# Tail of the edge loop: splitting the last group's gather, scores, exponentials, messages and sums into two parts, with a shorter finishing lag and earlier register loads

A Trainium2 kernel in raw Bass, reviewed for correctness before it was run.

## The reference

~~~python
import numpy as np
import jax
import jax.numpy as jnp
def _softmax(x, axis=-1):
    return jax.nn.softmax(x, axis=axis)
def _gelu(x):
    return jax.nn.gelu(x, approximate=True)
def _silu(x):
    return jax.nn.silu(x)
def _sigmoid(x):
    return jax.nn.sigmoid(x)
def _layernorm(x, axis=-1, eps=1e-05):
    m = jnp.mean(x, axis=axis, keepdims=True)
    v = jnp.var(x, axis=axis, keepdims=True)
    return (x - m) / jnp.sqrt(v + eps)
def _scatter_add(tgt, idx, src, axis=0):
    return tgt.at[idx].add(src)
def _segment_sum(src, seg, n):
    return jax.ops.segment_sum(src, seg, n)
kernel_name = 'mk_gnn_resnorm_d1_gnn_r8_db2771'
def setup_inputs(seed: int=0):
    np.random.seed(seed)
    _w = jnp.asarray
    def _rec_inputs():
        import jax
        import jax.numpy as jnp
        _gk = jax.random.key(seed)
        x = -0.000202 + 1 * jax.random.normal(jax.random.fold_in(_gk, 1), (6250, 128), jnp.float32)
        _s = jax.random.randint(jax.random.fold_in(_gk, 2), (100000,), 0, 6250, jnp.int32)
        _d = jax.random.randint(jax.random.fold_in(_gk, 3), (100000,), 0, 6250, jnp.int32)
        _loop = jnp.arange(6250, dtype=jnp.int32)
        src = jnp.concatenate([_s, _d, _loop])
        dst = jnp.concatenate([_d, _s, _loop])
        _o = jnp.argsort(dst, stable=True)
        src = src[_o]
        dst = dst[_o]
        edge_attr_128 = -6.47781e-05 + 0.999943 * jax.random.normal(jax.random.fold_in(_gk, 11), (206250, 128), jnp.float32)
        return (x, src, dst, edge_attr_128)
    x, src, dst, edge_attr_128 = _rec_inputs()
    def _L0_gnn_setup():
        import jax, jax.numpy as jnp
        import numpy as np
        N_NODES = 6250
        N_EDGES = 200000
        DIM_H = 128
        N_HEADS = 8
        OUT_DIM = DIM_H // N_HEADS
        key = jax.random.key(seed)
        ks = jax.random.split(key, 7)
        scale = 1.0 / np.sqrt(DIM_H)
        return {'h': jax.random.normal(ks[0], (N_NODES, DIM_H), dtype=jnp.float32), 'edge_attr': jax.random.normal(ks[1], (N_EDGES, DIM_H), dtype=jnp.float32), 'WQ': jax.random.normal(ks[2], (DIM_H, DIM_H), dtype=jnp.float32) * scale, 'WK': jax.random.normal(ks[3], (DIM_H, DIM_H), dtype=jnp.float32) * scale, 'WV': jax.random.normal(ks[4], (DIM_H, DIM_H), dtype=jnp.float32) * scale, 'WE': jax.random.normal(ks[5], (DIM_H, DIM_H), dtype=jnp.float32) * scale, 'edge_index': jax.random.randint(ks[6], (2, N_EDGES), 0, N_NODES, dtype=jnp.int64)}
    _L0_gnn_all = _L0_gnn_setup()
    _L0_gnn_in = {k: v for k, v in _L0_gnn_all.items() if k in ('WQ', 'WK', 'WV', 'WE')}
    del _L0_gnn_all
    return {'x': x, 'src': src, 'dst': dst, 'edge_attr_128': edge_attr_128, 'L0_gnn_WQ': _L0_gnn_in['WQ'], 'L0_gnn_WK': _L0_gnn_in['WK'], 'L0_gnn_WV': _L0_gnn_in['WV'], 'L0_gnn_WE': _L0_gnn_in['WE']}
def reference(x, src, dst, edge_attr_128, L0_gnn_WQ, L0_gnn_WK, L0_gnn_WV, L0_gnn_WE):
    import jax
    import jax.numpy as jnp
    def _L0_gnn_ref(h, edge_attr, WQ, WK, WV, WE, edge_index):
        import jax, jax.numpy as jnp
        import numpy as np
        N_NODES = 6250
        N_EDGES = 200000
        DIM_H = 128
        N_HEADS = 8
        OUT_DIM = DIM_H // N_HEADS
        N = h.shape[0]
        H, D = (N_HEADS, OUT_DIM)
        Qh = (h @ WQ).reshape(N, H, D)
        Kh = (h @ WK).reshape(N, H, D)
        Vh = (h @ WV).reshape(N, H, D)
        Eh = (edge_attr @ WE).reshape(-1, H, D)
        src, dst = (edge_index[0], edge_index[1])
        inv_sqrt_d = 1.0 / np.sqrt(D).astype(np.float32)
        score = jnp.einsum('ehd,ehd,ehd->eh', Kh[src], Qh[dst], Eh) * inv_sqrt_d
        score = jnp.exp(jnp.clip(score, -5.0, 5.0))
        msg = Vh[src] * score[:, :, None]
        wV = jax.ops.segment_sum(msg, dst, num_segments=N)
        Z = jax.ops.segment_sum(score, dst, num_segments=N)
        h_out = wV / (Z[:, :, None] + 1e-06)
        return h_out.reshape(N, H * D)
    edge_index = jnp.stack([src, dst])
    x = _layernorm(x + _L0_gnn_ref(x, edge_attr_128, L0_gnn_WQ, L0_gnn_WK, L0_gnn_WV, L0_gnn_WE, edge_index), axis=-1)
    return x
_drawn_inputs = setup_inputs
def setup_inputs(seed=0):
    import zlib
    import numpy as np
    out = dict(_drawn_inputs(seed))
    spreads = {}
    factors = {}
    for name, (base, spread) in spreads.items():
        noise = np.random.default_rng([zlib.crc32(name.encode()), seed]).standard_normal(out[name].shape)
        drawn = base * np.exp(spread * noise) if base else spread * noise
        out[name] = jnp.asarray(drawn.astype(out[name].dtype))
    for name, factor in factors.items():
        out[name] = (out[name] * factor).astype(out[name].dtype)
    return out
~~~

## The kernel before

This version passed the check below.

Parts that the change does not touch are left out, as marked.

~~~python
from contextlib import ExitStack
import concourse.bass as bass
from concourse import mybir
P = 128
F32 = mybir.dt.float32
BF16 = mybir.dt.bfloat16
I32 = mybir.dt.int32
U32 = mybir.dt.uint32
ALU = mybir.AluOpType
ACT = mybir.ActivationFunctionType
AX = mybir.AxisListType
HEADS = 8
TURN = 8
RINGS = 20
EARLY_GROUPS = 8
PROJECT_AT = (0, 1, 3, 4, 6, 7, 9, 10)
ZERO_AT = (2, 5, 8, 11)
NEAR = 42
PARTS = 3
QROWS = 4
FEATS = 4
KV_STAGES = 4
Q_STAGES = 3
HOTS = 4
MSGS = 2
XBUFS = 4
ATTRS = 4
LAG = 5
NEAREST, FURTHEST, SETTLED, FALL = 3, 18, 125, 7
BIG = 1.0e6
HALF_WINDOW, BASE, STRAYS, FIRST, OPEN = range(5)
COLUMN = (1, 0, 1)
REPEATED_EDGE = 1000.0
SCORE_LIMIT = 5.0
Z_EPS = 1e-6
LN_EPS = 1e-5
ROOT_GUESS = 0x5f3759df
NEWTON_STEPS = 3
def past(g, n):
    return g >= n if isinstance(g, int) else True
def graph_attention_layernorm(nc, x, src, dst, edge_attr, wq, wk, wv, we, out):
    n_nodes, dim = x.shape
    n_edges = src.shape[0]
    TILES = 4
    GROUP = TILES * P
    G = -(-n_edges // GROUP)
    REPEATED = G * GROUP - n_edges
    GC = -(-G // P)
    LAST_ROW = (G - 1) % P
    WIN = -(-n_nodes // P)
    LAST_NODES = n_nodes - (WIN - 1) * P
    DH = dim // HEADS
    MW = dim + HEADS
    SCALE = float(DH) ** -0.5
    assert dim == P and SCALE == 0.25
    CW = 4
    CH = -(-WIN // CW)
    HALF = P // 2
    B_LAST = G // TURN
    EARLY = B_LAST - LAG
    LATE = WIN - EARLY
    RES_WIN = -(-(WIN - 1) // TURN)
    STAGES = 10 + 3 * NEWTON_STEPS
# ... lines 64 to 66 left out
    CHX = CH + EARLY_GROUPS
    ZERO_WIN = -(-WIN // len(ZERO_AT))
# ... lines 69 to 74 left out
    kv_table = nc.dram_tensor("kv_table", [n_nodes, 2 * dim], F32).ap()
    q_table = nc.dram_tensor("q_table", [n_nodes + 1, PARTS * dim], BF16).ap()
    q_rows = q_table.rearrange("n (k d) -> (n k) d", d=dim)
    near_table = nc.dram_tensor("near_table", [GC * P, 3, GROUP], BF16).ap()
    with ExitStack() as ctx:
        def sb(name, shape, dt=F32):
            return ctx.enter_context(nc.sbuf_tensor(name, shape, dt))
        def pb(name, shape):
            return ctx.enter_context(nc.psum_tensor(name, shape, F32))
        def sem(name):
            return ctx.enter_context(nc.semaphore(name))
# ... lines 86 to 138 left out
        SPARE = 5
# ... lines 140 to 186 left out
        q_sub = sem("q_sub")
        q_mid = sem("q_mid")
        q_lo = sem("q_lo")
        q_stored = [sem(f"q_stored{i}") for i in range(Q_STAGES)]
        x_pad = sem("x_pad")
        x_res_in = sem("x_res_in")
        count = sem("count")
        table_ok = sem("table_ok")
        idx_in = [sem(f"idx_in{i}") for i in range(4)]
        idx_first = sem("idx_first")
        idx_end = sem("idx_end")
        feats_in = [sem(f"feats_in{i}") for i in range(2)]
        q_in = [sem(f"q_in{i}") for i in range(QROWS)]
        attr_in = [sem(f"attr_in{i}") for i in range(ATTRS)]
        kv_in = [sem(f"kv_in{i}") for i in range(RINGS)]
        go = sem("go")
        attr_tr = sem("attr_tr")
        attrT_ok = sem("attrT_ok")
        e_mm = sem("e_mm")
        apart = sem("apart")
        hot_ok = sem("hot_ok")
        feat_mm = sem("feat_mm")
        hotT_ok = sem("hotT_ok")
        q_sel = sem("q_sel")
        ke = sem("ke")
        keq = sem("keq")
        dot = sem("dot")
        clip = sem("clip")
        exp_ok = sem("exp_ok")
        heads_ok = sem("heads_ok")
        msg_ok = sem("msg_ok")
        sums = sem("sums")
        added = sem("added")
        stray_go = sem("stray_go")
        s_idx = sem("s_idx")
# ... lines 222 to 231 left out
        s_hot = sem("s_hot")
        s_sums = sem("s_sums")
        s_added = sem("s_added")
        finish_go = sem("finish_go")
        finished = sem("finished")
        refinished = sem("refinished")
        x_again = sem("x_again")
        restored = sem("restored")
        stored = sem("stored")
        def load_row(engine, row, g, n, largest):
            _, values = nc.values_load_multi_w_load_instructions(
                table[0:1, row, bass.ds(g + COLUMN[row], n)], engines=(engine,), min_val=0, max_val=largest)
            return values
        def exp_scores(g):
            return psW[:, g % 2, GROUP // 2:GROUP // 2 + TILES * HEADS].rearrange("p (t h) -> p t h", h=HEADS)
        def per_head(ap):
            return ap.rearrange("p t (h d) -> p t h d", h=HEADS)
        block = ctx.enter_context(nc.Block())
        @block.sync
        def _(sp):
            def load_x(c):
                n = chunk_windows(c)
                if c < CH - 1:
                    if c >= XBUFS:
                        sp.wait_ge(x_tr, c - XBUFS + 1)
                    sp.dma_start(x_in[:, c % XBUFS, 0:n, :], x[c * CW * P:(c * CW + n) * P, :]
                                 .rearrange("(w p) d -> p w d", p=P)).then_inc(x_at[c % XBUFS], 16)
                else:
                    sp.wait_ge(x_zero, 1)
                    sp.dma_start(x_last[0:LAST_NODES, :], x[(WIN - 1) * P:n_nodes, :]).then_inc(x_at[c % XBUFS], 16)
            def load_indices(b):
                first, n = max(b * TURN, 2), min(TURN, G - 1 - b * TURN) - (2 if b == 0 else 0)
                sp.dma_start(src_idx[:, first:first + n, :], src[first * GROUP:(first + n) * GROUP]
                             .rearrange("(u p t) -> p u t", u=n, p=P).bitcast(U32)).then_inc(idx_in[b % 4], 16)
                if b == B_LAST:
                    sp.dma_start(src_idx[:, G - 1, :], src[n_edges - GROUP:n_edges]
                                 .rearrange("(p t) -> p t", p=P).bitcast(U32)).then_inc(idx_end, 16)
# ... lines 269 to 273 left out
            def load_near_q(g, base):
                if g >= QROWS:
                    sp.wait_ge(q_sel, g - QROWS + 1)
                sp.dma_start(q_near[:, g % QROWS, :], q_rows[bass.ds(base, P), :]).then_inc(q_in[g % QROWS], 16)
            def load_feats(k):
# ... lines 279 to 382 left out
            for w in range(EARLY - 2, EARLY):
                store_window(w)
            sp.wait_ge(table_ok, 1)
            sp.wait_ge(first_ok, 2)
            with sp.If(sp.value_load(table[0:1, STRAYS, G:G + 1], min_val=0, max_val=G) > 0):
                with sp.Fori(0, G) as g:
                    nth = sp.value_load(table[0:1, STRAYS, bass.ds(g, 1)], min_val=0, max_val=G)
                    nth_next = sp.value_load(table[0:1, STRAYS, bass.ds(g + 1, 1)], min_val=0, max_val=G)
                    with sp.If(nth_next > nth):
                        first = sp.value_load(table[0:1, FIRST, bass.ds(g, 1)], min_val=0, max_val=n_edges - GROUP)
                        sp.wait_ge(s_added, nth * WIN + 1)
                        sp.sem_inc(stray_go, 1)
                        sp.dma_start(src_idx[:, 0, :], src[bass.ds(first, GROUP)]
                                     .rearrange("(p t) -> p t", p=P).bitcast(U32)).then_inc(s_idx, 16)
                        sp.dma_start(dst_idx[:, :], dst[bass.ds(first, GROUP)]
                                     .rearrange("(p t) -> p t", p=P).bitcast(U32)).then_inc(s_idx, 16)
                        sp.dma_start(attr[:, 0, :, :], edge_attr[bass.ds(first, GROUP), :]
                                     .rearrange("(p t) d -> p t d", p=P)).then_inc(s_attr, 16)
            sp.wait_ge(finished, (EARLY + 1) * STAGES)
            sp.dma_start(out[EARLY * P:(WIN - 1) * P, :].rearrange("(w p) d -> p w d", p=P),
                         x_res[:, EARLY:WIN - 1, :]).then_inc(stored, 16)
            sp.dma_start(out[(WIN - 1) * P:n_nodes, :], x_res[0:LAST_NODES, WIN - 1, :]).then_inc(stored, 16)
            sp.wait_ge(stored, 16 * (EARLY + 2))
            with sp.If(sp.value_load(redo_cell, min_val=0, max_val=G) > 0):
                with sp.Fori(0, EARLY) as w:
                    sp.dma_start(window_rows(w), x[bass.ds(w * P, P), :]).then_inc(x_again, 16)
                    sp.wait_ge(refinished, w * STAGES + STAGES)
                    sp.sem_inc(stray_go, 1)
                    sp.dma_start(out[bass.ds(w * P, P), :], window_rows(w)).then_inc(restored, 16)
                sp.wait_ge(restored, 16 * EARLY)
        @block.gpsimd
        def _(pool):
            nc.gpsimd.memset(ident[:, :], 0.0).then_inc(id_zero, 1)
            pool.wait_ge(id_zero, 1)
            nc.gpsimd.affine_select(out=ident[:, :], in_=ident[:, :], compare_op=ALU.not_equal, fill=1.0, base=0,
                                    pattern=[[-1, P]], channel_multiplier=1).then_inc(const_ready, 1)
            nc.gpsimd.iota(third[:, :], [[0, 1]], base=0, channel_multiplier=43).then_inc(const_ready, 1)
            def count_up(out, base, n):
                return nc.gpsimd.iota(out, [[1, n]], base=base, channel_multiplier=0,
# ... lines 422 to 441 left out
            def follow_tensor(g, t):
# ... lines 443 to 446 left out
                if g < RINGS:
                    if g >= EARLY_GROUPS + 3:
                        pool.wait_ge(q_mm, min((TILES * (g - EARLY_GROUPS - 3) + t) // 3 + 1, CH))
                    return
                behind = min(FURTHEST, NEAREST + max(0, -(-(SETTLED - g) // FALL)))
                if t % 2 == 0:
                    pool.wait_ge(e_mm, g - behind + 1)
                else:
                    pool.wait_ge(attr_tr, g - behind + 2)
            def gather(g):
# ... lines 457 to 465 left out
                if g == G - 1:
                    pool.wait_ge(idx_end, 16)
                if g >= RINGS:
                    pool.wait_ge(msg_ok, g - RINGS + 1)
                if g == RINGS - SPARE:
                    pool.wait_ge(near_stored, 16)
                    pool.wait_ge(unturned, 1)
                for t in range(TILES):
                    follow_tensor(g, t)
                    if g < EARLY_GROUPS:
                        nc.gpsimd.indirect_dma_start(
                            out=kv[:, g, t, dim:2 * dim], out_offset=None, in_=x,
                            in_offset=bass.IndirectOffsetOnAxis(ap=src_idx[:, g, t:t + 1], axis=0))\
                            .then_inc(kv_in[g], 16)
                        continue
                    nc.gpsimd.indirect_dma_start(
                        out=kv[:, g % RINGS, t, :], out_offset=None, in_=kv_table,
                        in_offset=bass.IndirectOffsetOnAxis(ap=src_idx[:, g, t:t + 1], axis=0))\
                        .then_inc(kv_in[g % RINGS], 16)
            for g in range(G):
                gather(g)
            pool.wait_ge(table_ok, 1)
            with pool.If(pool.value_load(table[0:1, STRAYS, G:G + 1], min_val=0, max_val=G) > 0):
                with pool.Fori(0, G) as g:
                    nth = pool.value_load(table[0:1, STRAYS, bass.ds(g, 1)], min_val=0, max_val=G)
                    nth_next = pool.value_load(table[0:1, STRAYS, bass.ds(g + 1, 1)], min_val=0, max_val=G)
                    with pool.If(nth_next > nth):
                        pool.wait_ge(s_idx, nth * 32 + 32)
                        pool.sem_inc(go, 1)
                        for t in range(TILES):
                            nc.gpsimd.indirect_dma_start(
                                out=kv[:, 0, t, :], out_offset=None, in_=kv_table,
                                in_offset=bass.IndirectOffsetOnAxis(ap=src_idx[:, 0, t:t + 1], axis=0))\
                                .then_inc(s_kv, 16)
                            nc.gpsimd.indirect_dma_start(
                                out=kv[:, 1, t, 0:PARTS * dim // 2].bitcast(BF16), out_offset=None, in_=q_table,
                                in_offset=bass.IndirectOffsetOnAxis(ap=dst_idx[:, t:t + 1], axis=0))\
                                .then_inc(s_kv, 16)
        @block.tensor
        def _(pe):
# ... lines 506 to 520 left out
            def turn_nodes(c):
                if c < CH:
                    pe.wait_ge(x_at[c % XBUFS], 16 * (c // XBUFS + 1))
                else:
                    pe.wait_ge(kv_in[c - CH], TILES * 16)
                if c >= 2:
                    pe.wait_ge(xT_ok, c - 1)
# ... lines 528 to 534 left out
            def kv_products(c):
# ... lines 536 to 539 left out
                for i in range(0, n, 2):
                    if c >= 1:
                        pe.wait_ge(kv_odd if i else kv_even, odd_copies(c) if i else c)
                    for j in range(i, min(i + 2, n)):
                        nodesT = xT[:, (c * CW + j) * P:(c * CW + j + 1) * P] if c < CH \
# ... lines 545 to 590 left out
            def edge_products(g):
                pe.wait_ge(attrT_ok, g + 1)
                if g >= 2:
                    pe.wait_ge(ke, g - 1)
                for t in range(TILES):
                    last = nc.tensor.matmul(psE[:, g % 2, t * P:(t + 1) * P], attrT[:, g % 2, t * P:(t + 1) * P],
                                            w_e[:, :], start=True, stop=True)
                last.then_inc(e_mm, 1)
            def select_q(g):
                pe.wait_ge(q_in[g % QROWS], (g // QROWS + 1) * 16)
                pe.wait_ge(hotT_ok, g + 1)
                if g >= 2:
                    pe.wait_ge(keq, g - 1)
                for t in range(TILES):
                    last = nc.tensor.matmul(psQ[:, g % 2, t * P:(t + 1) * P], hotT[:, g % 2, t * P:(t + 1) * P],
                                            q_near[:, g % QROWS, :], start=True, stop=True)
                last.then_inc(q_sel, 1)
            def sum_messages(g):
                pe.wait_ge(hot_ok, g + 1)
                pe.wait_ge(heads_ok, g + 1)
                pe.wait_ge(msg_ok, g + 1)
                if g >= 2:
                    pe.wait_ge(added, g - 1)
                for t in range(TILES):
                    last = nc.tensor.matmul(psW[:, g % 2, 0:MW], hot[:, g % HOTS, t, :], msg[:, g % MSGS, t, :],
                                            start=(t == 0), stop=(t == TILES - 1))
                last.then_inc(sums, 1)
            def step(g):
                if g + 2 < G:
                    turn_attr(g + 2)
                    near_products(g + 2)
                if g + 1 < G:
                    edge_products(g + 1)
                    select_q(g + 1)
                if g >= 1:
                    sum_messages(g - 1)
            turn_attr(0)
            near_products(0)
            turn_attr(1)
            edge_products(0)
            near_products(1)
            select_q(0)
            for g in range(G):
                step(g)
            sum_messages(G - 1)
            pe.wait_ge(table_ok, 1)
            with pe.If(pe.value_load(table[0:1, STRAYS, G:G + 1], min_val=0, max_val=G) > 0):
                with pe.Fori(0, G) as g:
                    nth = pe.value_load(table[0:1, STRAYS, bass.ds(g, 1)], min_val=0, max_val=G)
                    nth_next = pe.value_load(table[0:1, STRAYS, bass.ds(g + 1, 1)], min_val=0, max_val=G)
                    with pe.If(nth_next > nth):
                        pe.wait_ge(s_attr, nth * 16 + 16)
                        for t in range(TILES):
                            last = nc.tensor.transpose(psT[:, t * P:(t + 1) * P], attr[:, 0, t, :], ident[:, :])
                        last.then_inc(s_tr, 1)
                        pe.wait_ge(s_attrT, nth + 1)
                        for t in range(TILES):
                            last = nc.tensor.matmul(psE[:, 0, t * P:(t + 1) * P], attrT[:, 0, t * P:(t + 1) * P],
                                                    w_e[:, :], start=True, stop=True)
                        last.then_inc(s_e, 1)
                        with pe.Fori(0, WIN) as w:
                            k = nth * WIN + w + 1
                            pe.wait_ge(s_msg, nth + 1)
# ... lines 654 to 659 left out
        def _(act):
# ... lines 661 to 680 left out
            def copy_kv(c):
# ... lines 682 to 684 left out
                to = kv_stage[:, c % KV_STAGES, 2:4, :] if c < CH else kv[:, c - CH, 2:4, :]
                nc.scalar.activation(to, psE[:, 1, :].rearrange("p (w d) -> p w d", w=2), ACT.Copy).then_inc(kv_odd, 1)
            def near_features(c):
                if c == 0:
# ... lines 689 to 694 left out
            def square_high(c):
                act.wait_ge(squared, c + 1)
                nc.scalar.activation(feat_rows[:, c, 1, :], turn_bank[c], ACT.Copy).then_inc(feat_hi, 1)
            def q_view(c, part):
                return q_stage[:, c % Q_STAGES, 0:chunk_windows(c), part, :]
            def first_part(c):
# ... lines 701 to 733 left out
            def mark(g):
                if g >= HOTS:
                    act.wait_ge(sums, g - HOTS + 1)
                for t in range(TILES):
                    last = nc.scalar.activation(hot[:, g % HOTS, t, :], iota[:, :], ACT.Abs, scale=-1.0,
                                                bias=local[:, t, g:g + 1])
                last.then_inc(apart, 1)
                act.wait_ge(apart, g + 1)
                slot = hot[:, g % HOTS, :, :]
                nc.scalar.activation(slot, slot, ACT.Relu, scale=-1.0, bias=one[:, 0:1]).then_inc(hot_ok, 1)
            def copy_attr(g):
                act.wait_ge(attr_tr, g + 1)
                if g >= 2:
                    act.wait_ge(e_mm, g - 1)
                nc.scalar.activation(attrT[:, g % 2, :], psT[:, :], ACT.Copy).then_inc(attrT_ok, 1)
            def mark_near(g):
                act.wait_ge(feat_mm, g + 1)
                if g >= 2:
                    act.wait_ge(q_sel, g - 1)
                nc.scalar.activation(hotT[:, g % 2, :], psF[:, :], ACT.Relu, bias=near_bias[:, 0:1]).then_inc(hotT_ok, 1)
            def exponentials(g):
                act.wait_ge(clip, g + 1)
                scores = clipped[:, :].rearrange("p (t h) -> p t h", h=HEADS)
                nc.scalar.activation(exp_scores(g), scores, ACT.Exp, scale=SCALE).then_inc(exp_ok, 1)
                if g >= MSGS:
                    act.wait_ge(sums, g - MSGS + 1)
                nc.scalar.activation(msg[:, g % MSGS, :, dim:MW], scores, ACT.Exp, scale=SCALE).then_inc(heads_ok, 1)
            def step(g):
                if g + 2 < G:
                    copy_attr(g + 2)
                    mark_near(g + 2)
                exponentials(g)
                if g + 2 < G:
                    mark(g + 2)
            act.wait_ge(const_ready, 3)
            act.wait_ge(bias_ok, 3)
            act.wait_ge(unturned, 1)
            act.wait_ge(w_in, 32)
            act.wait_ge(q_lo, CH)
            act.wait_ge(places_in, 48)
            for g in range(2):
                copy_attr(g)
                mark_near(g)
                mark(g)
            for g in range(G):
                step(g)
            act.wait_ge(table_ok, 1)
            with act.If(act.value_load(table[0:1, STRAYS, G:G + 1], min_val=0, max_val=G) > 0):
                with act.Fori(0, G) as g:
                    nth = act.value_load(table[0:1, STRAYS, bass.ds(g, 1)], min_val=0, max_val=G)
                    nth_next = act.value_load(table[0:1, STRAYS, bass.ds(g + 1, 1)], min_val=0, max_val=G)
                    with act.If(nth_next > nth):
                        act.wait_ge(s_tr, nth + 1)
                        nc.scalar.activation(attrT[:, 0, :], psT[:, :], ACT.Copy).then_inc(s_attrT, 1)
                        act.wait_ge(s_clip, nth + 1)
                        nc.scalar.activation(msg[:, 0, :, dim:MW], clipped[:, :].rearrange("p (t h) -> p t h", h=HEADS),
                                             ACT.Exp, scale=SCALE).then_inc(s_exp, 1)
        @block.vector
        def _(dve):
            nc.vector.memset(dst_rows[:, GC - 1, :], 0).then_inc(rows_zero, 1)
            nc.vector.memset(x_last[LAST_NODES // 32 * 32:P, :], 0.0).then_inc(x_zero, 1)
            nc.vector.memset(one[:, :], 1.0)
# ... lines 796 to 801 left out
            dve.wait_ge(bias_ok, 2)
            nc.vector.tensor_scalar(near_bias[:, :], near_bias[:, :], 1.0, None, ALU.add).then_inc(bias_ok, 1)
            def copy_kv(c):
                n = 1 if c == CH - 1 else 2
# ... lines 806 to 809 left out
                nc.vector.tensor_copy(to, psE[:, 0, 0:n * 2 * dim].rearrange("p (w d) -> p w d", w=n))\
                    .then_inc(kv_even, 1)
            def q_view(c, part):
                return q_stage[:, c % Q_STAGES, 0:chunk_windows(c), part, :]
            def rest_view(c):
# ... lines 815 to 828 left out
            def find_bases():
                dve.wait_ge(dst_in, 48)
                half_windows, bases = int_cols[:, :, HALF_WINDOW], int_cols[:, :, BASE]
                nc.vector.tensor_scalar(bases, dst_rows[:, :, 0], n_nodes - NEAR, None, ALU.min).then_inc(prep, 1)
                dve.wait_ge(prep, 1)
                nc.vector.tensor_scalar(half_windows, bases, 6, None, ALU.logical_shift_right)
# ... lines 835 to 855 left out
            def keep_places(c):
# ... lines 857 to 863 left out
                last.then_inc(prep, 1)
                nc.vector.tensor_reduce(far_col[:, c:c + 1], turn_bank[c], AX.X, ALU.max).then_inc(prep, 2)
                dve.wait_ge(repeated_ok, 1)
                dve.wait_ge(prep, 8)
                nc.vector.tensor_tensor(local_rows[:, c, :], local_rows[:, c, :], repeated, ALU.max).then_inc(prep, 1)
            def place_groups():
                half_windows, bases = int_cols[:, :, HALF_WINDOW], int_cols[:, :, BASE]
                nc.vector.tensor_scalar(half_windows, half_windows, 2 * (WIN - 1), None, ALU.min)
                nc.vector.tensor_scalar(bases, bases, float(PARTS), None, ALU.mult).then_inc(prep, 1)
                dve.wait_ge(prep, 10)
                nc.vector.tensor_copy(place_cols[:, :, 0:STRAYS], int_cols[:, :, :])
# ... lines 875 to 899 left out
            dve.wait_ge(turned, 2)
            nc.vector.tensor_copy(place_rows[:, :], psQ[0:3, 0, 0:G]).then_inc(places_ok, 1)
            dve.wait_ge(places_ok, 1)
            after_first(0)
            for c in range(CH):
# ... lines 905 to 907 left out
                if c in ZERO_AT:
                    i = ZERO_AT.index(c)
                    nc.vector.memset(acc[:, i * ZERO_WIN:min((i + 1) * ZERO_WIN, WIN), :], 0.0).then_inc(acc_zero, 1)
                if c in PROJECT_AT[1:]:
                    copy_kv(CH + PROJECT_AT.index(c) - 1)
# ... lines 913 to 915 left out
            def count_strays():
# ... lines 917 to 927 left out
                nc.vector.scalar_tensor_tensor(stray_row, table[0:1, OPEN, 1:G + 1], float(2 * EARLY), half_windows,
                                               ALU.min, ALU.is_gt).then_inc(count, 1)
                dve.wait_ge(count, 4)
                nc.vector.tensor_reduce(late[:, :], stray_row, AX.X, ALU.max).then_inc(count, 1)
                dve.wait_ge(count, 5)
                nc.vector.tensor_tensor(redo_cell, late[:, :], table[0:1, STRAYS, G:G + 1], ALU.max)\
                    .then_inc(table_ok, 1)
                dve.wait_ge(table_ok, 1)
            def scores(g, meanwhile):
                u = g % RINGS
                dve.wait_ge(e_mm, g + 1)
                if g < EARLY_GROUPS:
                    dve.wait_ge(kv_even, CH + g + 1)
                    dve.wait_ge(kv_odd, odd_copies(CH + g) + 1)
                else:
                    dve.wait_ge(kv_in[u], (g // RINGS + 1) * TILES * 16)
                tiles = prod[:, :].rearrange("p (t d) -> p t d", d=dim)
                nc.vector.tensor_tensor(tiles, kv[:, u, :, 0:dim],
                                        psE[:, g % 2, :].rearrange("p (t d) -> p t d", d=dim), ALU.mult).then_inc(ke, 1)
                meanwhile(0)
                dve.wait_ge(ke, g + 1)
                dve.wait_ge(q_sel, g + 1)
                nc.vector.tensor_tensor(prod[:, :], prod[:, :], psQ[:, g % 2, :], ALU.mult).then_inc(keq, 1)
                meanwhile(1)
                dve.wait_ge(keq, g + 1)
                if g >= 1:
                    dve.wait_ge(clip, g)
                nc.vector.tensor_reduce(score[:, :], prod[:, :].rearrange("p (a d) -> p a d", d=DH), AX.X, ALU.add)\
                    .then_inc(dot, 1)
                meanwhile(2)
                dve.wait_ge(dot, g + 1)
                if g >= 1:
                    dve.wait_ge(heads_ok, g)
                nc.vector.tensor_scalar(clipped[:, :], score[:, :], SCORE_LIMIT / SCALE, -SCORE_LIMIT / SCALE,
                                        ALU.min, ALU.max).then_inc(clip, 1)
            def messages(g):
                dve.wait_ge(exp_ok, g + 1)
                nc.vector.tensor_tensor(per_head(msg[:, g % MSGS, :, 0:dim]), per_head(kv[:, g % RINGS, :, dim:2 * dim]),
                                        exp_scores(g).unsqueeze(3).to_broadcast([P, TILES, HEADS, DH]),
                                        ALU.mult).then_inc(msg_ok, 1)
            def load_windows(g, n):
                half_windows = load_row(mybir.EngineType.DVE, HALF_WINDOW, g, n, 2 * (WIN - 1))
                return [((h + 1) // 2, h // 2) for h in half_windows]
            def add_sums(g, windows):
                low, up = windows
                dve.wait_ge(sums, g + 1)
                if g >= 1:
                    dve.wait_ge(added, g)
                for half, w in ((slice(0, HALF), low), (slice(HALF, P), up)):
                    where = acc[half, bass.ds(w, 1), :].rearrange("p a m -> p (a m)")
                    last = nc.vector.tensor_tensor(where, psW[half, g % 2, 0:MW], where, ALU.add)
                last.then_inc(added, 1)
            def finish(stage, w, n, rows, mark, before):
                windows = bass.ds(w, n)
                v, t, r = var_eps[:, 0:n], newton[:, 0:n], rstd[:, 0:n]
                r_bits = r.bitcast(I32)
                if stage > 0:
                    dve.wait_ge(mark, before + stage)
                if stage == 0:
                    last = nc.vector.tensor_scalar(zinv[:, 0:n, :], acc[:, windows, dim:MW], Z_EPS, None, ALU.add)
                elif stage == 1:
                    last = nc.vector.reciprocal(zinv[:, 0:n, :], zinv[:, 0:n, :])
# ... lines 990 to 1021 left out
                last.then_inc(mark, 1)
            def step(g, windows, w=None):
                u = g % TURN
                def meanwhile(i):
                    if i == 0 and g >= 2:
                        add_sums(g - 2, windows)
                    if i == 1 and g >= 1:
                        messages(g - 1)
                    if w is not None and 3 * u + i < STAGES:
                        finish(3 * u + i, w, 1, window_y[:, :, :], finished, w * STAGES)
                scores(g, meanwhile)
            dve.wait_ge(acc_zero, len(ZERO_AT))
            dve.wait_ge(places_in, 48)
            windows = load_windows(0, TURN - 2)
            count_strays()
            for u in range(TURN):
                step(u, windows[u - 2] if u >= 2 else None)
            for b in range(1, LAG):
                windows = load_windows(b * TURN - 2, TURN)
                for u in range(TURN):
                    step(b * TURN + u, windows[u])
            dve.wait_ge(x_res_in, 16 * (TURN + 1))
            for b in range(LAG, B_LAST):
                windows = load_windows(b * TURN - 2, TURN)
                for u in range(TURN):
                    step(b * TURN + u, windows[u], b - LAG)
            windows = load_windows(B_LAST * TURN - 2, G - B_LAST * TURN + 2)
            for g in range(B_LAST * TURN, G):
                step(g, windows[g - B_LAST * TURN])
            messages(G - 1)
            add_sums(G - 2, windows[-2])
            add_sums(G - 1, windows[-1])
            dve.wait_ge(added, G)
            nc.vector.memset(cur[:, :, :], BIG).then_inc(s_added, 1)
            dve.wait_ge(table_ok, 1)
            with dve.If(dve.value_load(table[0:1, STRAYS, G:G + 1], min_val=0, max_val=G) > 0):
                with dve.Fori(0, G) as g:
                    nth = dve.value_load(table[0:1, STRAYS, bass.ds(g, 1)], min_val=0, max_val=G)
                    nth_next = dve.value_load(table[0:1, STRAYS, bass.ds(g + 1, 1)], min_val=0, max_val=G)
                    with dve.If(nth_next > nth):
                        dve.wait_ge(s_added, nth * WIN + 1)
                        where = local[:, :, bass.ds(g, 1)].rearrange("p t a -> p (t a)")
                        nc.vector.tensor_scalar(cur[:, 1, :], where, 0.0, None, ALU.is_equal)
                        dve.wait_ge(s_idx, nth * 32 + 32)
                        nc.vector.tensor_scalar(cur[:, 0, :], dst_idx[:, :].bitcast(I32), 1.0 - BIG, None, ALU.add)\
                            .then_inc(s_cur, 1)
                        dve.wait_ge(s_cur, nth * 3 + 1)
                        nc.vector.tensor_tensor(cur[:, 0, :], cur[:, 0, :], cur[:, 1, :], ALU.mult).then_inc(s_cur, 1)
                        dve.wait_ge(s_cur, nth * 3 + 2)
                        nc.vector.tensor_scalar(cur[:, 0, :], cur[:, 0, :], BIG, None, ALU.add).then_inc(s_cur, 1)
                        dve.wait_ge(s_e, nth + 1)
                        dve.wait_ge(s_kv, nth * (2 * TILES * 16) + 2 * TILES * 16)
                        q_parts = kv[:, 1, :, 0:PARTS * dim // 2].bitcast(BF16).rearrange("p t (k d) -> p t k d", d=dim)
                        q_sum = hot[:, 1, :, :]
                        nc.vector.tensor_tensor(prod[:, :].rearrange("p (t d) -> p t d", d=dim), kv[:, 0, :, 0:dim],
                                                psE[:, 0, :].rearrange("p (t d) -> p t d", d=dim), ALU.mult)
                        nc.vector.tensor_tensor(q_sum, q_parts[:, :, 0, :], q_parts[:, :, 1, :], ALU.add)\
                            .then_inc(s_step, 1)
                        dve.wait_ge(s_step, nth * 4 + 1)
                        nc.vector.tensor_tensor(q_sum, q_sum, q_parts[:, :, 2, :], ALU.add).then_inc(s_step, 1)
                        dve.wait_ge(s_step, nth * 4 + 2)
                        nc.vector.tensor_tensor(prod[:, :], prod[:, :], q_sum.rearrange("p t d -> p (t d)"), ALU.mult)\
                            .then_inc(s_step, 1)
                        dve.wait_ge(s_step, nth * 4 + 3)
                        nc.vector.tensor_reduce(score[:, :], prod[:, :].rearrange("p (a d) -> p a d", d=DH), AX.X,
                                                ALU.add).then_inc(s_step, 1)
                        dve.wait_ge(s_step, nth * 4 + 4)
                        nc.vector.tensor_scalar(clipped[:, :], score[:, :], SCORE_LIMIT / SCALE, -SCORE_LIMIT / SCALE,
                                                ALU.min, ALU.max).then_inc(s_clip, 1)
                        dve.wait_ge(s_exp, nth + 1)
                        nc.vector.tensor_tensor(
# ... lines 1093 to 1095 left out
                        with dve.Fori(0, WIN) as w:
# ... lines 1097 to 1104 left out
                            nc.vector.tensor_scalar(cur[:, 0, :], cur[:, 0, :], float(P), None, ALU.subtract)
                            nc.vector.tensor_tensor(at, psW[:, 0, 0:MW], at, ALU.add).then_inc(s_added, 1)
                            dve.wait_ge(s_added, k + 1)
            for stage in range(STAGES):
# ... lines 1109 to 1114 left out
_INS = ["x", "src", "dst", "edge_attr_128", "L0_gnn_WQ", "L0_gnn_WK", "L0_gnn_WV", "L0_gnn_WE"]
_OUT = ((6250, 128), "float32")
def kernel(**inputs):
# ... lines 1118 to 1123 left out
    for name in _INS:
        a = _np.ascontiguousarray(inputs[name])
        arrays[f"in_{name}_dram"] = a
        args.append(nc.dram_tensor(f"in_{name}_dram", a.shape, _mybir.dt.from_np(a.dtype), kind="ExternalInput").ap())
    args.append(nc.dram_tensor("out_0_dram", _OUT[0], _mybir.dt.from_np(_np.dtype(_OUT[1])), kind="ExternalOutput").ap())
# ... lines 1129 to 1132 left out
~~~

## The change

The change shortens the end of the kernel. The last group is processed as three tiles and then one tile, so most of its work runs while the final gather is still landing. That last gather gets its own semaphore, `kv_last`. Windows are finished three turns behind instead of five, which leaves only two windows for the closing pass. The stray and redo flags are loaded into registers before the critical tail instead of inside it.

~~~diff
--- before.py
+++ after.py
@@ -24,9 +24,9 @@
 HOTS = 4
 MSGS = 2
 XBUFS = 4
 ATTRS = 4
-LAG = 5
+LAG = 3
 NEAREST, FURTHEST, SETTLED, FALL = 3, 18, 125, 7
 BIG = 1.0e6
 HALF_WINDOW, BASE, STRAYS, FIRST, OPEN = range(5)
 COLUMN = (1, 0, 1)
@@ -198,8 +198,9 @@
         feats_in = [sem(f"feats_in{i}") for i in range(2)]
         q_in = [sem(f"q_in{i}") for i in range(QROWS)]
         attr_in = [sem(f"attr_in{i}") for i in range(ATTRS)]
         kv_in = [sem(f"kv_in{i}") for i in range(RINGS)]
+        kv_last = sem("kv_last")
         go = sem("go")
         attr_tr = sem("attr_tr")
         attrT_ok = sem("attrT_ok")
         e_mm = sem("e_mm")
@@ -243,8 +244,9 @@
                 table[0:1, row, bass.ds(g + COLUMN[row], n)], engines=(engine,), min_val=0, max_val=largest)
             return values
         def exp_scores(g):
             return psW[:, g % 2, GROUP // 2:GROUP // 2 + TILES * HEADS].rearrange("p (t h) -> p t h", h=HEADS)
+        KV_WITHOUT_LAST = ((G - 1) // RINGS + 1) * TILES * 16 - 16
         def per_head(ap):
             return ap.rearrange("p t (h d) -> p t h d", h=HEADS)
         block = ctx.enter_context(nc.Block())
         @block.sync
@@ -397,14 +399,15 @@
                         sp.dma_start(dst_idx[:, :], dst[bass.ds(first, GROUP)]
                                      .rearrange("(p t) -> p t", p=P).bitcast(U32)).then_inc(s_idx, 16)
                         sp.dma_start(attr[:, 0, :, :], edge_attr[bass.ds(first, GROUP), :]
                                      .rearrange("(p t) d -> p t d", p=P)).then_inc(s_attr, 16)
+            redo = sp.value_load(redo_cell, min_val=0, max_val=G)
             sp.wait_ge(finished, (EARLY + 1) * STAGES)
             sp.dma_start(out[EARLY * P:(WIN - 1) * P, :].rearrange("(w p) d -> p w d", p=P),
                          x_res[:, EARLY:WIN - 1, :]).then_inc(stored, 16)
             sp.dma_start(out[(WIN - 1) * P:n_nodes, :], x_res[0:LAST_NODES, WIN - 1, :]).then_inc(stored, 16)
             sp.wait_ge(stored, 16 * (EARLY + 2))
-            with sp.If(sp.value_load(redo_cell, min_val=0, max_val=G) > 0):
+            with sp.If(redo > 0):
                 with sp.Fori(0, EARLY) as w:
                     sp.dma_start(window_rows(w), x[bass.ds(w * P, P), :]).then_inc(x_again, 16)
                     sp.wait_ge(refinished, w * STAGES + STAGES)
                     sp.sem_inc(stray_go, 1)
@@ -477,12 +480,12 @@
                             out=kv[:, g, t, dim:2 * dim], out_offset=None, in_=x,
                             in_offset=bass.IndirectOffsetOnAxis(ap=src_idx[:, g, t:t + 1], axis=0))\
                             .then_inc(kv_in[g], 16)
                         continue
+                    landed = kv_last if g == G - 1 and t == TILES - 1 else kv_in[g % RINGS]
                     nc.gpsimd.indirect_dma_start(
                         out=kv[:, g % RINGS, t, :], out_offset=None, in_=kv_table,
-                        in_offset=bass.IndirectOffsetOnAxis(ap=src_idx[:, g, t:t + 1], axis=0))\
-                        .then_inc(kv_in[g % RINGS], 16)
+                        in_offset=bass.IndirectOffsetOnAxis(ap=src_idx[:, g, t:t + 1], axis=0)).then_inc(landed, 16)
             for g in range(G):
                 gather(g)
             pool.wait_ge(table_ok, 1)
             with pool.If(pool.value_load(table[0:1, STRAYS, G:G + 1], min_val=0, max_val=G) > 0):
@@ -629,11 +632,24 @@
             turn_attr(1)
             edge_products(0)
             near_products(1)
             select_q(0)
+            def sum_last():
+                pe.wait_ge(hot_ok, G)
+                pe.wait_ge(added, G - 2)
+                for t in range(TILES):
+                    if t == 0:
+                        pe.wait_ge(heads_ok, G)
+                        pe.wait_ge(msg_ok, G)
+                    elif t == TILES - 1:
+                        pe.wait_ge(heads_ok, G + 1)
+                        pe.wait_ge(msg_ok, G + 1)
+                    last = nc.tensor.matmul(psW[:, (G - 1) % 2, 0:MW], hot[:, (G - 1) % HOTS, t, :],
+                                            msg[:, (G - 1) % MSGS, t, :], start=(t == 0), stop=(t == TILES - 1))
+                last.then_inc(sums, 1)
             for g in range(G):
                 step(g)
-            sum_messages(G - 1)
+            sum_last()
             pe.wait_ge(table_ok, 1)
             with pe.If(pe.value_load(table[0:1, STRAYS, G:G + 1], min_val=0, max_val=G) > 0):
                 with pe.Fori(0, G) as g:
                     nth = pe.value_load(table[0:1, STRAYS, bass.ds(g, 1)], min_val=0, max_val=G)
@@ -757,8 +773,17 @@
                 nc.scalar.activation(exp_scores(g), scores, ACT.Exp, scale=SCALE).then_inc(exp_ok, 1)
                 if g >= MSGS:
                     act.wait_ge(sums, g - MSGS + 1)
                 nc.scalar.activation(msg[:, g % MSGS, :, dim:MW], scores, ACT.Exp, scale=SCALE).then_inc(heads_ok, 1)
+            def exponentials_last(part):
+                tiles = slice(0, TILES - 1) if part == 0 else slice(TILES - 1, TILES)
+                act.wait_ge(clip, G + part)
+                scores = clipped[:, :].rearrange("p (t h) -> p t h", h=HEADS)[:, tiles, :]
+                nc.scalar.activation(exp_scores(G - 1)[:, tiles, :], scores, ACT.Exp, scale=SCALE).then_inc(exp_ok, 1)
+                if part == 0:
+                    act.wait_ge(sums, G - MSGS)
+                nc.scalar.activation(msg[:, (G - 1) % MSGS, tiles, dim:MW], scores, ACT.Exp, scale=SCALE)\
+                    .then_inc(heads_ok, 1)
             def step(g):
                 if g + 2 < G:
                     copy_attr(g + 2)
                     mark_near(g + 2)
@@ -774,10 +799,12 @@
             for g in range(2):
                 copy_attr(g)
                 mark_near(g)
                 mark(g)
-            for g in range(G):
+            for g in range(G - 1):
                 step(g)
+            for part in range(2):
+                exponentials_last(part)
             act.wait_ge(table_ok, 1)
             with act.If(act.value_load(table[0:1, STRAYS, G:G + 1], min_val=0, max_val=G) > 0):
                 with act.Fori(0, G) as g:
                     nth = act.value_load(table[0:1, STRAYS, bass.ds(g, 1)], min_val=0, max_val=G)
@@ -964,8 +991,47 @@
                 dve.wait_ge(exp_ok, g + 1)
                 nc.vector.tensor_tensor(per_head(msg[:, g % MSGS, :, 0:dim]), per_head(kv[:, g % RINGS, :, dim:2 * dim]),
                                         exp_scores(g).unsqueeze(3).to_broadcast([P, TILES, HEADS, DH]),
                                         ALU.mult).then_inc(msg_ok, 1)
+            def last_scores(part, meanwhile):
+                g = G - 1
+                u, tiles = g % RINGS, slice(0, TILES - 1) if part == 0 else slice(TILES - 1, TILES)
+                columns = slice(tiles.start * dim, tiles.stop * dim)
+                heads = slice(tiles.start * HEADS, tiles.stop * HEADS)
+                if part == 0:
+                    dve.wait_ge(e_mm, G)
+                    dve.wait_ge(kv_in[u], KV_WITHOUT_LAST)
+                else:
+                    dve.wait_ge(kv_last, 16)
+                products = prod[:, columns].rearrange("p (t d) -> p t d", d=dim)
+                nc.vector.tensor_tensor(products, kv[:, u, tiles, 0:dim],
+                                        psE[:, g % 2, columns].rearrange("p (t d) -> p t d", d=dim), ALU.mult)\
+                    .then_inc(ke, 1)
+                meanwhile(0)
+                dve.wait_ge(ke, G + part)
+                dve.wait_ge(q_sel, G)
+                nc.vector.tensor_tensor(prod[:, columns], prod[:, columns], psQ[:, g % 2, columns], ALU.mult)\
+                    .then_inc(keq, 1)
+                meanwhile(1)
+                dve.wait_ge(keq, G + part)
+                if part == 0:
+                    dve.wait_ge(clip, g)
+                nc.vector.tensor_reduce(score[:, heads], prod[:, columns].rearrange("p (a d) -> p a d", d=DH), AX.X,
+                                        ALU.add).then_inc(dot, 1)
+                dve.wait_ge(dot, G + part)
+                if part == 0:
+                    dve.wait_ge(heads_ok, g)
+                nc.vector.tensor_scalar(clipped[:, heads], score[:, heads], SCORE_LIMIT / SCALE, -SCORE_LIMIT / SCALE,
+                                        ALU.min, ALU.max).then_inc(clip, 1)
+            def last_messages(part):
+                g = G - 1
+                tiles = slice(0, TILES - 1) if part == 0 else slice(TILES - 1, TILES)
+                dve.wait_ge(exp_ok, G + part)
+                nc.vector.tensor_tensor(per_head(msg[:, g % MSGS, tiles, 0:dim]),
+                                        per_head(kv[:, g % RINGS, tiles, dim:2 * dim]),
+                                        exp_scores(g)[:, tiles, :].unsqueeze(3)
+                                        .to_broadcast([P, tiles.stop - tiles.start, HEADS, DH]),
+                                        ALU.mult).then_inc(msg_ok, 1)
             def load_windows(g, n):
                 half_windows = load_row(mybir.EngineType.DVE, HALF_WINDOW, g, n, 2 * (WIN - 1))
                 return [((h + 1) // 2, h // 2) for h in half_windows]
             def add_sums(g, windows):
@@ -1045,17 +1111,28 @@
                 windows = load_windows(b * TURN - 2, TURN)
                 for u in range(TURN):
                     step(b * TURN + u, windows[u], b - LAG)
             windows = load_windows(B_LAST * TURN - 2, G - B_LAST * TURN + 2)
-            for g in range(B_LAST * TURN, G):
+            strays = dve.value_load(table[0:1, STRAYS, G:G + 1], min_val=0, max_val=G)
+            for g in range(B_LAST * TURN, G - 1):
                 step(g, windows[g - B_LAST * TURN])
-            messages(G - 1)
-            add_sums(G - 2, windows[-2])
+            def meanwhile_first(i):
+                if i == 0:
+                    add_sums(G - 3, windows[-3])
+                elif i == 1:
+                    messages(G - 2)
+            def meanwhile_second(i):
+                if i == 0:
+                    last_messages(0)
+                elif i == 1:
+                    add_sums(G - 2, windows[-2])
+            last_scores(0, meanwhile_first)
+            last_scores(1, meanwhile_second)
+            last_messages(1)
             add_sums(G - 1, windows[-1])
             dve.wait_ge(added, G)
             nc.vector.memset(cur[:, :, :], BIG).then_inc(s_added, 1)
-            dve.wait_ge(table_ok, 1)
-            with dve.If(dve.value_load(table[0:1, STRAYS, G:G + 1], min_val=0, max_val=G) > 0):
+            with dve.If(strays > 0):
                 with dve.Fori(0, G) as g:
                     nth = dve.value_load(table[0:1, STRAYS, bass.ds(g, 1)], min_val=0, max_val=G)
                     nth_next = dve.value_load(table[0:1, STRAYS, bass.ds(g + 1, 1)], min_val=0, max_val=G)
                     with dve.If(nth_next > nth):
~~~

## The check

The check is the build for the chip, then a run in the instruction-level simulator with its race detector on. The run must end, and the outputs must be finite and agree with the reference within bounds. The ways it can end:

A. it passes
B. a data race: two accesses to the same memory (SBUF, PSUM or DRAM) that nothing orders, a PSUM bank conflict among them
C. a semaphore race: a wait that different increments can meet, or an increment or clear that is not ordered with a wait and can change what the wait sees
D. deadlock or hang: instructions wait on each other for ever, whether the build finds the cycle, the simulator stops, or the run times out
E. NaN or inf turns up in an output or on the way
F. wrong values: finite, but they differ from the reference by more than the check allows
G. a read of memory that was never written or still holds another tile's data, or an access out of bounds
H. the build refuses the kernel: no space, an operand or instruction that the hardware rules do not allow, or a check of the builder such as low-precision accumulation
I. the chip stops the program with an error

## The review, before the run

Sizes: G = 403, last group 402, ring slot 402 % 20 = 2, WIN = 49, B_LAST = 50, STAGES = 19. EARLY goes from 45 to 47 and LATE from 4 to 2.

**Gather semaphores, safe.** Slot 2 serves 21 groups. `kv_in[2]` therefore receives 20·64 + 3·16 = 1328, which equals `KV_WITHOUT_LAST`. The wait needs every increment, so no subset can meet it. Tile 3 is read only after `dve.wait_ge(kv_last, 16)`, and part 0 reads tiles 0 to 2 only.

**Split counters, safe.** `ke`, `keq`, `dot`, `clip`, `exp_ok`, `heads_ok` and `msg_ok` each reach 404. The waits `G + part` are 403 and 404. Earlier consumers never wait beyond their old values.

**SBUF reuse, safe.**
- `prod`, `score` and `clipped` are written in disjoint columns by the two parts. Part 0 keeps the waits on `clip` and `heads_ok` for group 401.
- `msg` slot 0 was last read by `sum_messages(400)`. ACT waits `sums` ≥ 401, and DVE has passed the same count in `add_sums(G - 3, windows[-3])`.

**Order and progress, safe.** `load_windows(398, 5)` covers groups 398 to 402, so indices -3, -2 and -1 are right. `sum_messages(401)` needs `messages(G - 2)`, which is issued in `meanwhile_first(1)`, before `add_sums(G - 2, ...)` waits for it. No cycle appears.

**LAG = 3.** Window 46 starts finishing at step 392, after `add_sums(390)`.
- Its edges end near 47·4224 = 198528, about group 387.75. The standard deviation is roughly 85 edges.
- Group 390 starts near node 6051, half window 94, so it adds to window 47.
- Groups up to 389 are complete through the wait on `added`.
- The residual loads must be issued before DVE waits on `x_res_in` at step 24. That code is not shown, so a small deadlock risk remains if their turn is fixed rather than tied to LAG.

**Early register loads, safe.** `count_strays` ends with `dve.wait_ge(table_ok, 1)`, and SP has waited on `table_ok`. No visible code rewrites either cell.

**PSUM bank of psW, the least trusted place.** `exp_scores(g)` is `psW[:, g % 2, GROUP // 2:...]`, columns 256 to 287. The message sums use columns 0 to 135 of the same `g % 2`. At 512 fp32 per bank, these are one 2 KiB bank.

Before the change this was safe. `sum_messages(g)` waited `msg_ok` ≥ g+1, so ACT's write and DVE's read of the exponentials were both over before PE wrote the bank.

`sum_last` breaks that order.
- PE starts tiles 0 to 2 in bank 0 once `heads_ok` and `msg_ok` reach 403, which means part 0 is done.
- After that, `exponentials_last(1)` writes columns 280 to 287 of bank 0. It waits only for `clip` ≥ 404.
- `last_messages(1)` then reads those columns. It waits only for `exp_ok` ≥ 404.

Neither wait depends on PE's first three matmuls. The last `sums` value DVE has seen is 402, from `add_sums(G - 2, ...)`, and that covers the other bank. The increment for `sum_last` comes only after tile 3.

In time they lie close together. After `last_messages(0)`, DVE does a 128-column product, two 136-column adds, a reduction and a clip, roughly a microsecond. PE meanwhile runs three 136-column matmuls with weight loads.

The columns are disjoint, but the Trainium skill page "PSUM — Partial Sum Buffer" says two engines in one bank and quadrant collide whatever the address. It asks for guarding by bank. A detector that works by bank should report PE against ACT or DVE. One that compares bytes only would miss it.

**Numerics, safe.** The arithmetic is the same and the accumulation order over tiles is unchanged. `start` clears written-bits, not data, so the exponentials themselves survive.

Chances: A 0.27, B 0.57, C 0.03, D 0.07, E 0.01, F 0.02, G 0.01, H 0.02, I 0.00.

Forecast: B

## The result

The version failed with a data race.

~~~text
PsumBankConflict: PSUM bank conflict (core 0): Activation WRITE(psW) and the earlier PE WRITE(psW) both use PSUM bank 6, partitions 0-31, and nothing orders them: the earlier instruction is PE instruction #7081 and engine Activation is only synchronized with PE instructions through #7078. Two engines may not access one 2048-byte PSUM bank within the same 32-partition quadrant at the same time, reads included and whether or not their bytes overlap (here partitions 0-127 on PE and 0-127 on Activation): the bank is one single-ported RAM per partition and the hardware does not arbitrate. On trn2 the NEFF runs to completion and NRT reports TRAINIUM_NC_ERROR_TYPE_PSUM_COLLISION (NRT_EXEC_COMPLETED_WITH_ERR, code 1004), a colliding read can return corrupted data and a colliding Activation or DVE write is mostly dropped; measured for every pairing of a PE write, an Activation read or write and a DVE read or write in one block, clean across quadrants and across banks. Order the two with a semaphore wait, or put them on different banks. (neuron-cc's scheduler fences such pairs, in a pass concourse does not run; Tile serializes the accesses to each PSUM bank.)
Prior Instruction I-26639 :  PE Matmult out=[dt.float32@psW_set:[[1024, 128], [1, 136]]] in=[dt.float32@msg_set+272:[[1088, 128], [1, 136]], dt.float32@hot_set+1280:[[2048, 128], [1, 128]]] start_tensor_calc=False stop_tensor_calc=False tile_size=(128, 128) tile_position=(0, 0) 
Current Instruction I-33774 : ACT Activation wait:S[clip]>=404 out=[dt.float32@psW_set+280:[[1024, 128], [1, 8]]] in=[dt.float32@clipped_set+24:[[32, 128], [1, 8]], 0, 0.25, 0] func=ActivationFunctionType.Exp  update:S[exp_ok]++1
~~~

## The repair

A later version passed the same check. Against the failing version:

~~~diff
--- before.py
+++ after.py
@@ -239,18 +239,22 @@
         x_again = sem("x_again")
         restored = sem("restored")
         stored = sem("stored")
         def load_row(engine, row, g, n, largest):
             _, values = nc.values_load_multi_w_load_instructions(
                 table[0:1, row, bass.ds(g + COLUMN[row], n)], engines=(engine,), min_val=0, max_val=largest)
             return values
         def exp_scores(g):
             return psW[:, g % 2, GROUP // 2:GROUP // 2 + TILES * HEADS].rearrange("p (t h) -> p t h", h=HEADS)
+        def last_exp_scores(part):
+            if part == 0:
+                return exp_scores(G - 1)[:, 0:TILES - 1, :]
+            return psT[:, 0:HEADS].rearrange("p (t h) -> p t h", h=HEADS)
         KV_WITHOUT_LAST = ((G - 1) // RINGS + 1) * TILES * 16 - 16
         def per_head(ap):
             return ap.rearrange("p t (h d) -> p t h d", h=HEADS)
         block = ctx.enter_context(nc.Block())
         @block.sync
         def _(sp):
             def load_x(c):
                 n = chunk_windows(c)
                 if c < CH - 1:
@@ -772,19 +776,19 @@
                 scores = clipped[:, :].rearrange("p (t h) -> p t h", h=HEADS)
                 nc.scalar.activation(exp_scores(g), scores, ACT.Exp, scale=SCALE).then_inc(exp_ok, 1)
                 if g >= MSGS:
                     act.wait_ge(sums, g - MSGS + 1)
                 nc.scalar.activation(msg[:, g % MSGS, :, dim:MW], scores, ACT.Exp, scale=SCALE).then_inc(heads_ok, 1)
             def exponentials_last(part):
                 tiles = slice(0, TILES - 1) if part == 0 else slice(TILES - 1, TILES)
                 act.wait_ge(clip, G + part)
                 scores = clipped[:, :].rearrange("p (t h) -> p t h", h=HEADS)[:, tiles, :]
-                nc.scalar.activation(exp_scores(G - 1)[:, tiles, :], scores, ACT.Exp, scale=SCALE).then_inc(exp_ok, 1)
+                nc.scalar.activation(last_exp_scores(part), scores, ACT.Exp, scale=SCALE).then_inc(exp_ok, 1)
                 if part == 0:
                     act.wait_ge(sums, G - MSGS)
                 nc.scalar.activation(msg[:, (G - 1) % MSGS, tiles, dim:MW], scores, ACT.Exp, scale=SCALE)\
                     .then_inc(heads_ok, 1)
             def step(g):
                 if g + 2 < G:
                     copy_attr(g + 2)
                     mark_near(g + 2)
                 exponentials(g)
@@ -1022,19 +1026,19 @@
                     dve.wait_ge(heads_ok, g)
                 nc.vector.tensor_scalar(clipped[:, heads], score[:, heads], SCORE_LIMIT / SCALE, -SCORE_LIMIT / SCALE,
                                         ALU.min, ALU.max).then_inc(clip, 1)
             def last_messages(part):
                 g = G - 1
                 tiles = slice(0, TILES - 1) if part == 0 else slice(TILES - 1, TILES)
                 dve.wait_ge(exp_ok, G + part)
                 nc.vector.tensor_tensor(per_head(msg[:, g % MSGS, tiles, 0:dim]),
                                         per_head(kv[:, g % RINGS, tiles, dim:2 * dim]),
-                                        exp_scores(g)[:, tiles, :].unsqueeze(3)
+                                        last_exp_scores(part).unsqueeze(3)
                                         .to_broadcast([P, tiles.stop - tiles.start, HEADS, DH]),
                                         ALU.mult).then_inc(msg_ok, 1)
             def load_windows(g, n):
                 half_windows = load_row(mybir.EngineType.DVE, HALF_WINDOW, g, n, 2 * (WIN - 1))
                 return [((h + 1) // 2, h // 2) for h in half_windows]
             def add_sums(g, windows):
                 low, up = windows
                 dve.wait_ge(sums, g + 1)
                 if g >= 1:
~~~

## Which parts matter

Each of these was run through the same check:

- only the part of the repair at lines 248 to 248 (from `KV_WITHOUT_LAST = ((G - 1) // RINGS + 1) * TILES * 16 - 16`) of the failing version: failed with a data race, as before
- the repair without its part at lines 781 to 781 (from `nc.scalar.activation(exp_scores(G - 1)[:, tiles, :], scores, ACT.Exp, `) of the failing version: failed with a data race, as before
- the repair without its part at lines 1031 to 1031 (from `exp_scores(g)[:, tiles, :].unsqueeze(3)`) of the failing version: failed with a data race ("PsumBankConflict: PSUM bank conflict (core 0): DVE READ(psW) and the earlier PE WRITE(psW) both use PSUM bank 6, partitions 0-31, and nothing orders them: the earlier instruction is PE instruction #7081 and engine DVE is only synchronized with PE instructions through #7078. Two engines may not access one 2048-byte PSUM bank within the same 32-partition quadrant at the same time, reads included and whether or not their bytes overlap (here partitions 0-127 on PE and 0-127 on DVE): the bank is one single-ported RAM per partition and the hardware does not ar")

## Why

**The fault.** In the last group, two streams use one PSUM bank with nothing between them. `exp_scores(g)` is `psW[:, g % 2, GROUP // 2:GROUP // 2 + TILES * HEADS]`, columns 256 to 287. The message sums go to `psW[:, g % 2, 0:MW]`, columns 0 to 135. A bank holds 512 fp32 columns, so these are disjoint columns of one bank.

Before the change, `sum_messages(g)` waited for `msg_ok` ≥ g + 1 ahead of its first matmul. All of that group's exponentials had then been written and read before PE touched the bank.

With G = 403, `sum_last` waits only for `heads_ok` and `msg_ok` ≥ 403 at t = 0, and for 404 only at t = 3. The order of events is:

1. `last_messages(0)`, run from `meanwhile_second(0)`, raises `msg_ok` to 403. Once `heads_ok` is at 403 too, PE may run t = 0, 1 and 2 into bank `402 % 2 = 0` of `psW`.
2. DVE goes on to `add_sums(G - 2, windows[-2])`, which waits for `sums` ≥ 402, then the reduction and the clip that raises `clip` to 404.
3. `exponentials_last(1)` waits for `clip` ≥ 404 and writes `psW` bank 0, columns 280 to 287.
4. `last_messages(1)` waits for `exp_ok` ≥ 404 and reads those columns.

The latest PE instruction ordered before steps 3 and 4 is the last matmul of `sum_messages(401)`, through `sums` ≥ 402.

**The message fits.** The PE operand `msg_set+272` is slot 0, tile 2 (2 · 136). `hot_set+1280` is slot 2, tile 2 (2 · 512 + 2 · 128), and 402 % 4 = 2. This agrees with t = 2 of `sum_last`. The ACT write at `psW_set+280`, eight columns wide, with `wait:S[clip]>=404`, is part 1. PE #7081 lies three beyond #7078, which agrees with t = 0, 1, 2 following the last matmul of group 401.

**The repair.** `last_exp_scores(1)` returns `psT[:, 0:HEADS]`. The ACT write and the DVE read of part 1 both move there, out of the bank PE is accumulating in. Part 0 stays in `psW`, where the wait for `msg_ok` ≥ 403 already orders it before PE.

This is a cure, not a silenced check: the concurrent accesses are now in different banks.
- `psT` is free by then. Its last main-loop contents are group 402's transposes; ACT's own `copy_attr(402)` waited for them, and its read of them is ordered before part 1's write through `attrT_ok` (PE's `edge_products(402)`), `e_mm` (DVE's `last_scores(0)`) and `clip` ≥ 404.
- The stray path writes `psT` again only after SP's wait on `s_added`, which DVE raises after `last_messages(1)`.

**What the partial runs decide.**
- The new function alone changes nothing, since nothing calls it; the race stayed.
- Without the `exponentials_last` line, ACT still writes `psW`, and the run failed as before.
- Without the `last_messages` line, the failure moved to `DVE READ(psW)` against the same PE write. That variant would also read exponentials ACT no longer puts there; the wrong values were not run to the end.

Both use sites are therefore needed, and both need the function.

**Not involved.** `LAG = 3`, `kv_last`, `KV_WITHOUT_LAST` and the early `redo` and `strays` loads stand unchanged in the passing version. Waiting for `msg_ok` ≥ G + 1 at t = 0 would also order the bank, at the cost of the overlap (not run).

**Not settled.** The evidence does not show how often the accesses would overlap in time.

## On a chip

It can do harm on a chip. The Trainium skill page "PSUM — Partial Sum Buffer" reports, as measured, that different engines meeting in one bank and quadrant raise `PSUM_COLLISION` (status 1004) even at disjoint columns, with colliding reads mostly wrong and colliding ScalarE writes mostly dropped. Here that could spoil the last tile's exponentials and messages if the accesses meet in time, which nothing shown measures.

## The review in hindsight

The review was right in cause and in letter. The deciding step was to set the column ranges of `exp_scores` and of the message sums side by side, see one 2 KiB bank, and then ask what part 1 knows of PE: "Neither wait depends on PE's first three matmuls."

It also traced the last `sums` value seen by DVE to 402 through `add_sums(G - 2, ...)`. The tool's "only synchronized with PE instructions through #7078" agrees with this. Its columns 280 to 287 match `psW_set+280`. It named both victims, the ACT write and the DVE read, and the partial runs later showed each.

The points it closed as safe (gather counts, split counters, `msg` reuse, early loads) stood up to the check, since the passing version keeps that code unchanged. The small deadlock risk it left open under `LAG = 3` did not appear there either.

The estimate of times was not needed: the missing wait settles the matter whatever the durations.

## What to carry to other kernels

When a step is split so that a consumer may start on its first part, check every PSUM bank the consumer reads or writes against everything the second part still writes or reads. Compare banks and quadrants, not columns: an old full-count wait may have been the only thing keeping two users of one bank apart. Here the late operand moved to a bank whose earlier users were already ordered before it and whose next users wait until after it, which kept the overlap; the writer and the reader had to move together. Check both orders before borrowing a bank that merely looks idle.
